# A change to a kernel

A Trainium2 kernel in raw Bass. Each change is traced through the code before it is run; then its result is given, and at the end why.

## The inputs

From the reference program:

~~~python
kernel_name = 'mk_seq_preln_d1_jaxref_r8_d4a0fb'
~~~

The reference program's inputs, by name, type and shape:

~~~text
L0_attn_x: float32 [2, 1024, 128]
L0_attn_Wq: float32 [512, 128]
L0_attn_Wk: float32 [512, 128]
L0_attn_Wv: float32 [1024, 128]
L0_attn_Wg: float32 [1024, 128]
L0_attn_Wo: float32 [128, 1024]
L0_attn_gn_weight: float32 [1024]
L0_attn_gn_bias: float32 [1024]
L0_ffn_centroids: float32 [8, 128]
L0_ffn_ln_g: float32 [8, 128]
L0_ffn_ln_b: float32 [8, 128]
L0_ffn_W1: float32 [8, 128, 512]
L0_ffn_b1: float32 [8, 512]
L0_ffn_W2: float32 [8, 512, 128]
L0_ffn_b2: float32 [8, 128]
~~~

## The kernel

This version passes the check below. Parts that the changes do not touch are left out, as marked.

~~~python
from contextlib import ExitStack
import numpy as np
import concourse.bass as bass
from concourse import mybir
F32 = mybir.dt.float32
F32R = mybir.dt.float32r
I32 = mybir.dt.int32
U32 = mybir.dt.uint32
ALU = mybir.AluOpType
ACT = mybir.ActivationFunctionType
AX = mybir.AxisListType
ds = bass.ds
P = 128
B, T, HID = 2, 1024, 128
H, D, V = 8, 64, 128
NC = T // P
HP = H // 2
E, F = 8, 512
FC = F // P
EPS = 1e-5
NTOK = B * T
NT = NTOK // P
SLOTS = NT + E - 1
RING = 4
LOADS = 8
ROW = 2 * HID + 8
ROWS = E * NTOK + (SLOTS - NT) * P
_at = 0
def _col(n):
    global _at
    _at += n
    return slice(_at - n, _at)
C_ID = _col(P)
C_COS = _col(NC * D)
C_SIN = _col(NC * D)
C_EPS = _col(NC * H)
C_KCOS = _col(NC * H * D // 2)
C_KSIN = _col(NC * H * D)
C_MASK = _col(P)
C_TRI = _col(P)
C_SLOT = _col(SLOTS)
C_SLOT_ROW = _col(SLOTS)
C_BASE = _col(E)
C_FIRST = _col(E)
C_STEP = _col(E * NT)
C_TOK = _col(NT)
C_ONES = _col(P)
C_ALL = _at
def constants():
# ... lines 50 to 65 left out
    c[:, C_MASK] = i[None, :] >= i[:, None]
    c[:, C_TRI] = i[:, None] < i[None, :]
    c[:, C_SLOT] = np.arange(SLOTS)
    c[:, C_SLOT_ROW] = P * np.arange(SLOTS)
# ... lines 70 to 76 left out
def preln_retention_moe_kernel(nc, x_in, wqkvg_in, wo_in, gn_in, cen_in, lng_in, lnb_in,
                               w1_in, b1_in, w2_in, b2_in, const_in, out):
    ctx = ExitStack()
    with ctx:
        def sb(name, shape, dt=F32):
            return ctx.enter_context(nc.sbuf_tensor(name, shape, dt))
        def sem(name):
            return ctx.enter_context(nc.semaphore(name))
        bucket = nc.dram_tensor("bucket", (ROWS, ROW), F32, kind="Internal").ap()
        cst = sb("cst", [P, C_ALL])
        x_all = sb("x_all", [P, B, NC, HID])
        w_raw = sb("w_raw", [P, 3072])
# ... lines 89 to 113 left out
        x2 = sb("x2", [P, B, HID])
# ... lines 115 to 131 left out
        bankA, bankB, bankC, bankD = [ctx.enter_context(nc.psum_tensor(f"bank{c}", [P, 512], F32)) for c in "ABCD"]
        ring = [bankA, bankD, bankB, bankC]
        bankU = [[ctx.enter_context(nc.psum_tensor(f"bankU{b}{par}", [P, 512], F32)) for par in range(2)] for b in range(B)]
        route = sb("route", [P, 128])
        best, first = [route[:, 2 * k:2 * k + 2] for k in range(2)]
        eq, chosen, before, placed = [route[:, 16 + 16 * k:32 + 16 * k].rearrange("p (b e) -> p b e", b=B) for k in range(4)]
# ... lines 138 to 154 left out
        b1_cur = sb("b1_cur", [P, RING, FC])
        ident = cst[:, C_ID]
        cos_t = cst[:, C_COS].rearrange("p (n d) -> p n d", d=D)
        sin_t = cst[:, C_SIN].rearrange("p (n d) -> p n d", d=D)
        kcos_t = cst[:, C_KCOS].rearrange("p (n h d) -> p n h d", n=NC, h=H)
        ksin_t = cst[:, C_KSIN].rearrange("p (n m) -> p n m", n=NC)
        eps_t = cst[:, C_EPS].rearrange("p (n h) -> p n h", n=NC)
        mask_t = cst[:, C_MASK].unsqueeze(1).broadcast_to([P, HP, P])
        def rotated(n, i):
            if i % 2 == 0:
                return rot_q[:, i // 2, :]
            return rot_k[:, ds(n % 2, 1), i // 2, :].rearrange("p a m -> p (a m)")
        def rotated_at(odd, i):
            return rot_k[:, odd, i // 2, :] if i % 2 else rot_q[:, i // 2, :]
# ... lines 169 to 192 left out
        wo_mm, x2_done = sem("wo_mm"), sem("x2_done")
        z_var, z_rstd, z_nb, z2_done, rn_done, rs_done = (sem(n) for n in ("z_var", "z_rstd", "z_nb", "z2_done", "rn_done", "rs_done"))
        cen_mm, cen_done = sem("cen_mm"), sem("cen_done")
        x2T_mm, x2T_done, lg_mm, lg_done = sem("x2T_mm"), sem("x2T_done"), sem("lg_mm"), sem("lg_done")
# ... lines 197 to 212 left out
        def _(sp):
            def load_experts():
                sp.dma_start(w1[:, :], w1_in).then_inc(w1_in_sem, 16)
                sp.dma_start(w2[:, :, :, :], w2_in).then_inc(w2_in_sem, 16)
                sp.dma_start(b1[:, :], b1_in).then_inc(b_in[0], 16)
                sp.dma_start(b2_rep[:, :], b2_in.partition_broadcast(P)).then_inc(b_in[1], 16)
            def load_keys_table(n0, n1, done):
                for cols in (C_KCOS, C_KSIN):
                    w = (cols.stop - cols.start) // NC
                    s = slice(cols.start + n0 * w, cols.start + n1 * w)
                    sp.dma_start(cst[:, s], const_in[:, s]).then_inc(done, 16)
            x_rows = x_in.rearrange("b (n p) d -> p b n d", p=P)
            for b in range(B):
                sp.dma_start(x_all[:, b, 0:2, :], x_rows[:, b, 0:2, :]).then_inc(x_in_sem[0], 16)
            sp.dma_start(cst[:, C_ID], const_in[:, C_ID]).then_inc(id_in, 16)
            for i in range(3):
                sp.dma_start(w_raw[:, 1024 * i:1024 * i + 1024], wqkvg_in[:, 1024 * i:1024 * i + 1024]).then_inc(w_in[i], 16)
            sp.dma_start(cst[:, P:C_KCOS.start], const_in[:, P:C_KCOS.start]).then_inc(c_in[0], 16)
            load_keys_table(0, 1, c_in[0])
            for b in range(B):
                sp.dma_start(x_all[:, b, 2:NC, :], x_rows[:, b, 2:NC, :]).then_inc(x_in_sem[1], 16)
            sp.dma_start(cst[:, C_MASK.start:C_ALL], const_in[:, C_MASK.start:C_ALL]).then_inc(c_in[1], 16)
            sp.dma_start(gn[:, :, :], gn_in).then_inc(small_in, 16)
            sp.dma_start(cen[:, :], cen_in).then_inc(small_in, 16)
# ... lines 237 to 245 left out
                if n == 2:
                    load_experts()
                sp.dma_start(blocks[:, :, n, :], fill_row.broadcast_to([P, E, 2 * ROW])).then_inc(fill_in[n], 16)
            sp.dma_start(bucket[E * NTOK:ROWS, :].rearrange("(k p) c -> p k c", p=P),
                         fill_row[:, :, 0:ROW].broadcast_to([P, SLOTS - NT, ROW])).then_inc(fill_in[NC - 1], 16)
            sp.wait_ge(plan_done, 1)
            for b in range(B):
                sp.wait_ge(pay_out[b], 16 * NC)
            for k in range(SLOTS):
                if k >= LOADS:
                    sp.wait_ge(e_out[(k - LOADS) % RING], 16 * ((k - LOADS) // RING + 1))
                r = sp.value_load(row_i[0:1, k:k + 1], min_val=0, max_val=ROWS - P)
                sp.dma_start(erow[:, k % LOADS, :], bucket[ds(r, P), :]).then_inc(e_in[k % LOADS], 16)
        @block.gpsimd
        def _(pool):
            chain = {"base": 0, "n": 0}
            def link(ins):
                chain["n"] += 1
                ins.then_inc(pool_chain, 1)
                pool.wait_ge(pool_chain, chain["base"] + chain["n"])
            pool.memset(half_row[:, :], -0.5).then_inc(pool_init, 1)
            pool.memset(fill[:, :], 1.0).then_inc(filled, 1)
            pool.memset(rows[:, :, :], 0.0).then_inc(pool_init, 1)
            pool.wait_ge(pool_init, 2)
            last_row = pool.to_reg(ROWS - 1)
            last_token = pool.to_reg(NTOK - 1)
            def rstd(out_ap, in_ap):
                return pool.tensor_tensor(out_ap, in_ap, half_row[:, 0:in_ap.shape[1]], ALU.pow)
            def rstd_heads(n, b):
                pool.wait_ge(u_var, 2 * n + b + 1)
                link(rstd(rs_u[:, b, :], ve_u[:, b, :]))
                pool.tensor_tensor(nb_u[:, b, :], mean_u[:, b, :], rs_u[:, b, :], ALU.mult).then_inc(u_rstd, 1)
            def rotate(n, i):
                pool.wait_ge(rot_mul, 4 * n + i + 1)
                pool.tensor_tensor(rotated(n, i), rotated(n, i), rot_sin[:, i % 2, :], ALU.add).then_inc(rot_add, 1)
            def gate(n, j):
                pool.wait_ge(za_done, 4 * n + j + 1)
                y = yT[:, 2 * j:2 * j + 2, :].rearrange("p h n -> p (h n)")
                pool.tensor_tensor(y, y, sg[:, ds(n % 2, 1), 2 * j:2 * j + 2, :].rearrange("p a h n -> p (a h n)"),
                                   ALU.mult).then_inc(y_done, 1)
            def name_rows(n):
                pool.tensor_copy(rows[:, :, 2 * HID:2 * HID + 1].rearrange("p b c -> p (b c)").bitcast(U32),
                                 cst[:, C_TOK][:, ds(n * B, B)]).then_inc(id_done, 1)
            def rows_ready(n):
                pool.wait_ge(to_row_done, n + 1)
                pool.wait_ge(rn_done, n + 1)
                pool.wait_ge(rs_done, n + 1)
                pool.wait_ge(id_done, n + 1)
            def to_bucket():
                for b in range(B):
                    pool.indirect_dma_start(out=bucket, in_=rows[:, b, :], in_offset=None,
                                            out_offset=bass.IndirectOffsetOnAxis(ap=to_row[:, b:b + 1], axis=0),
                                            bounds_check=last_row, oob_is_err=False).then_inc(pay_out[b], 16)
            def rstd_tokens(n):
                pool.wait_ge(z_var, n + 1)
                rstd(rs_z, tmp_z[2]).then_inc(z_rstd, 1)
                pool.wait_ge(z_rstd, 2 * n + 1)
                link(pool.tensor_tensor(pool_z, rs_z, rs_z, ALU.mult))
                link(pool.tensor_tensor(pool_z, pool_z, var_z, ALU.mult))
                link(pool.tensor_tensor(pool_z, pool_z, eps_x[:, 0:B], ALU.add))
                rstd(rs2_z, pool_z).then_inc(z_rstd, 1)
            def add_rows(n, stored):
                if stored:
                    for b in range(B):
                        pool.wait_ge(pay_out[b], 16 * n)
                name_rows(n)
                pool.wait_ge(z2_done, n + 1)
                pool.tensor_tensor(rows[:, :, 0:HID], x2[:, :, :], z2[:, :, :], ALU.add).then_inc(rs_done, 1)
            def step(n, prev2, prev):
                if prev:
                    gate(n - 1, 0)
                    gate(n - 1, 1)
                for i in range(4):
                    rotate(n + 1, i)
                if prev:
                    gate(n - 1, 2)
                    if prev2:
                        rows_ready(n - 2)
                    gate(n - 1, 3)
                if prev2:
                    to_bucket()
                rstd_heads(n, 0)
                rstd_heads(n, 1)
                if prev:
                    rstd_tokens(n - 1)
                    add_rows(n - 1, prev2)
            def last_step():
                n = NC - 1
                for j in range(4):
                    gate(n - 1, j)
                rstd_heads(n, 0)
                rstd_heads(n, 1)
                rows_ready(n - 2)
                to_bucket()
                rstd_tokens(n - 1)
                add_rows(n - 1, True)
                gate(n, 2)
                pool.wait_ge(fill_in[n - 1], 16)
                rows_ready(n - 1)
                to_bucket()
                rstd_tokens(n)
                add_rows(n, True)
                pool.wait_ge(fill_in[n], 32)
                rows_ready(n)
                to_bucket()
            def rstd_x(i, c):
                pool.wait_ge(x_var, i + 1)
                link(rstd(rs_x[:, c], ve_x[:, c]))
                pool.tensor_tensor(nb_x[:, c], mean_x[:, c], rs_x[:, c], ALU.mult).then_inc(x_nb, 1)
            rstd_x(0, slice(0, 2 * B))
            for i in range(4):
                rotate(0, i)
            rstd_x(1, slice(2 * B, NT))
            step(0, False, False)
            step(1, False, True)
            for n in range(NC - 2):
                pool.wait_ge(fill_in[n], 16)
            links = 3 + 2
            base = chain["n"]
            with pool.Fori(2, NC - 2) as n:
                chain.update(base=(n - 2) * links + base, n=0)
                step(n, True, True)
                assert chain["n"] == links, chain["n"]
            chain.update(base=(NC - 4) * links + base, n=0)
            step(NC - 2, True, True)
            last_step()
            for k in range(SLOTS):
                pool.wait_ge(eo_done, k + 1)
                pool.wait_ge(e_in[k % LOADS], 16 * (k // LOADS + 1))
                pool.indirect_dma_start(out=out.rearrange("b t d -> (b t) d"), in_=eout[:, k % RING, :], in_offset=None,
                                        out_offset=bass.IndirectOffsetOnAxis(
                                            ap=erow[:, k % LOADS, 2 * HID:2 * HID + 1].bitcast(U32), axis=0),
                                        bounds_check=last_token, oob_is_err=False).then_inc(e_out[k % RING], 16)
            for j in range(RING):
                pool.wait_ge(e_out[j], 16 * len(range(j, SLOTS, RING)))
        @block.scalar
        def _(act):
            def normalise_x(n):
                if isinstance(n, int) and n == 0:
                    act.wait_ge(x_nb, 1)
                else:
                    act.wait_ge(xT_mm, n)
                for b in range(B):
                    a = act.activation(xn[:, b, :], x_all[:, b, ds(n, 1), :].rearrange("p a d -> p (a d)"), ACT.Identity,
                                       scale=rs_x[:, ds(n * B + b, 1)], bias=nb_x[:, ds(n * B + b, 1)])
                a.then_inc(xn_done, 1)
            def x_high(n):
                act.wait_ge(xT_mm, n + 1)
                act.activation(xT_hi[:, :, :].rearrange("p b t -> p (b t)"), bankU[0][1][:, 0:B * P], ACT.Copy).then_inc(xT_hi_done, 1)
            def normalise_heads(n, b, heads):
                act.wait_ge(u_rstd, 2 * n + b + 1)
                for h in heads:
                    a = act.activation(z[:, b, h * V:(h + 1) * V], bankU[b][h % 2][:, (h // 2) * V:(h // 2 + 1) * V], ACT.Identity,
                                       scale=rs_u[:, b, h:h + 1], bias=nb_u[:, b, h:h + 1])
                return a
            def open_gate(n, prev2):
                for j in range(4):
                    act.wait_ge(g_mm, 4 * n + j + 1)
                    if prev2:
                        act.wait_ge(y_done, 4 * n - 7 + j)
                    act.activation(sg[:, ds(n % 2, 1), 2 * j:2 * j + 2, :].rearrange("p a h n -> p (a h n)"),
                                   ring[j][:, :], ACT.Silu).then_inc(sg_done, 1)
            def weigh_heads(n, j):
                act.wait_ge(zT_mm, 4 * n + 1 + j)
                for h in (2 * j, 2 * j + 1):
                    a = act.activation(yT[:, h, :], bankU[j // 2][j % 2][:, (h % 2) * 256:(h % 2) * 256 + 256], ACT.Identity,
                                       scale=gn[:, 0, h:h + 1], bias=gn[:, 1, h:h + 1])
                a.then_inc(za_done, 1)
            def copy_x2(n, bank):
                act.wait_ge(x2T_mm, n + 1)
                act.activation(x2T[:, :, :].rearrange("p b t -> p (b t)"), bank[:, 0:B * P], ACT.Copy).then_inc(x2T_done, 1)
            def copy_logits(n, bank):
                act.wait_ge(lg_mm, n + 1)
                act.activation(logit[:, :, :].rearrange("p b e -> p (b e)"), bank[:, 256:256 + B * E], ACT.Copy).then_inc(lg_done, 1)
            def copy_v(n, i, done):
                act.wait_ge(v_mm, 4 * n + i + 1)
                act.activation(v_sb[:, i // 2, 512 * (i % 2):512 * (i % 2) + 512], ring[i][:, :], ACT.Copy).then_inc(done, 1)
            def copy_qk(n, half):
                for i in (2 * half, 2 * half + 1):
                    act.wait_ge(qkT_mm, 4 * n + i + 1)
                    act.activation(qkT[:, i, :], ring[i][:, :], ACT.Copy).then_inc(qkT_done[half], 1)
            def step(n, prev, next2):
                if prev:
                    for j in range(4):
                        weigh_heads(n - 1, j)
                open_gate(n + 1, prev)
                if next2:
                    normalise_x(n + 2)
                normalise_heads(n, 0, range(H)).then_inc(z_done, 1)
                if not prev:
                    x_high(n + 2)
                normalise_heads(n, 1, range(HP))
# ... lines 438 to 448 left out
            def last_step():
                n = NC - 1
                for j in range(4):
                    weigh_heads(n - 1, j)
                normalise_heads(n, 0, range(H)).then_inc(z_done, 1)
                copy_x2(n - 1, bankB)
                normalise_heads(n, 1, range(0, H, 2)).then_inc(z_done, 1)
                copy_logits(n - 1, bankB)
                for j in range(4):
                    weigh_heads(n, j)
                copy_x2(n, bankB)
                copy_logits(n, bankB)
# ... lines 461 to 485 left out
            def fetch_weights(k):
                j = k % RING
                e = act.value_load(expert_i[0:1, k:k + 1], min_val=0, max_val=E - 1)
                act.activation(w1_cur[:, j % 2, :], w1[:, ds(e * F, F)], ACT.Copy)
                act.activation(b1_cur[:, j, :], b1[:, ds(e * FC, FC)], ACT.Copy).then_inc(w1_done, 1)
                act.activation(w2_cur[:, j, :], w2[:, :, :, :].rearrange("p e c d -> p (e c d)")[:, ds(e * F, F)],
                               ACT.Copy).then_inc(w2_done, 1)
# ... lines 493 to 500 left out
        def _(pe):
            def split3(out_ap, l_hi, l_lo, r_hi, r_lo):
                pe.matmul(out_ap, l_hi, r_hi, start=True, stop=False)
                pe.matmul(out_ap, l_hi, r_lo, start=False, stop=False)
                return pe.matmul(out_ap, l_lo, r_hi, start=False, stop=True)
            def x_turn(n):
                pe.wait_ge(xn_done, n + 1)
                for b in range(B):
                    mm = pe.transpose(bankU[0][1][:, b * P:(b + 1) * P], xn[:, b, :], ident)
                mm.then_inc(xT_mm, 1)
            def project_qk(n, free, values):
                pe.wait_ge(xT_lo_done, n + 1)
                for i in range(4):
                    pe.wait_ge(free, values[i])
                    s = slice(1024 + 512 * (i % 2), 1536 + 512 * (i % 2))
                    split3(ring[i][:, :], xT_hi[:, i // 2, :], xT_lo[:, i // 2, :], w_hi[:, s], w_lo[:, s]).then_inc(qk_mm, 1)
            def project_g(n, prev3):
                pe.wait_ge(xT_lo_done, n + 1)
                for j in range(4):
                    if not (isinstance(n, int) and n == 0):
                        pe.wait_ge(rot_mul, 4 * n + j + 1)
                        if j == 0 and prev3:
                            pe.wait_ge(rank_read, n - 2)
                    for c in (2 * j, 2 * j + 1):
                        s = slice(c * P, (c + 1) * P)
                        mm = split3(ring[j][:, (c % 2) * 256:(c % 2) * 256 + 256], w_hi[:, s], w_lo[:, s],
                                    xT_hi[:, :, :].rearrange("p b t -> p (b t)"), xT_lo[:, :, :].rearrange("p b t -> p (b t)"))
                    mm.then_inc(g_mm, 1)
# ... lines 529 to 543 left out
            def turn_z(n, logits_read, has_x):
                pe.wait_ge(z_done, 2 * n + 2)
                if isinstance(n, int) and n == NC - 1:
                    pe.wait_ge(z_dve, 1)
                for j in range(4):
                    if j == 0 and logits_read is not None:
                        pe.wait_ge(lg_done, logits_read)
                    if j == 1 and has_x:
                        pe.wait_ge(xT_lo_done, n + 3)
                    for h in (2 * j, 2 * j + 1):
                        for b in range(B):
                            c = (h % 2) * 256 + b * P
                            mm = pe.transpose(bankU[j // 2][j % 2][:, c:c + P], z[:, b, h * V:(h + 1) * V], ident)
                    mm.then_inc(zT_mm, 1)
            def turn_qk(n, odd):
                for i in range(4):
                    pe.wait_ge(rot_add, 4 * n + i + 1)
                    pe.wait_ge(v_low_done if i < 2 else v_high_done, 2 * n + i % 2 + 1)
                    for p in range(HP):
                        mm = pe.transpose(ring[i][:, p * P:(p + 1) * P], rotated_at(odd, i)[:, p * P:(p + 1) * P], ident)
                    mm.then_inc(qkT_mm, 1)
            def rank_tokens(n, bank):
                pe.wait_ge(chosen_done, n + 1)
                o = bank[:, 0:B * E]
                pe.matmul(o, cst[:, C_TRI], chosen.rearrange("p b e -> p (b e)"), start=True, stop=False)
                pe.matmul(o, cst[:, C_ONES], before.rearrange("p b e -> p (b e)"), start=False, stop=True).then_inc(rank_mm, 1)
            def scores(n, b):
                pe.wait_ge(qkT_done[b], 2 * n + 2)
                for h in range(H):
                    par, p = h % 2, h // 2
                    q = qkT[par * D:(par + 1) * D, 2 * b, p * P:(p + 1) * P]
                    k = qkT[par * D:(par + 1) * D, 2 * b + 1, p * P:(p + 1) * P]
                    mm = pe.matmul(ring[2 * b + par][:, p * P:(p + 1) * P], k, q, start=True, stop=True)
                    if h >= H - 2:
                        mm.then_inc(sc_mm, 1)
            def project_out_pair(n, j):
                if j == 2:
                    pe.wait_ge(y_done, 4 * n + 1)
                else:
                    pe.wait_ge(y_dve, min(j, 2) + 1)
                for h in (2 * j, 2 * j + 1):
                    for b in range(B):
                        mm = pe.matmul([bankC, bankU[0][0]][b][:, 0:HID], yT[:, h, b * P:(b + 1) * P], wo[:, h, :],
                                       start=(h == 0), stop=(h == H - 1))
                return mm
            def project_out(n):
                pe.wait_ge(y_done, 4 * n + 4)
                for b in range(B):
                    for h in range(H):
                        mm = pe.matmul(bankA[:, b * HID:(b + 1) * HID], yT[:, h, b * P:(b + 1) * P], wo[:, h, :],
                                       start=(h == 0), stop=(h == H - 1))
                mm.then_inc(wo_mm, 1)
            def retain(n, b, prev):
                pe.wait_ge(sc_done, 4 * n + 2 * b + 2)
                if prev:
                    pe.wait_ge(za_done, 4 * n - 2 + 2 * b)
                    pe.wait_ge(st_done, 2 * n - 1 + b)
                if prev:
                    for p in range(HP):
                        for par in range(2):
                            hs = slice(par * D, (par + 1) * D)
                            pe.matmul(bankU[b][par][:, p * V:(p + 1) * V], qkT[hs, 2 * b, p * P:(p + 1) * P],
                                      state[hs, b, p * V:(p + 1) * V], start=p == 0, stop=False, skip_group_check=True)
                for p in range(HP):
                    for par in range(2):
                        h = 2 * p + par
                        mm = pe.matmul(bankU[b][par][:, p * V:(p + 1) * V], prob[:, b, par, p * P:(p + 1) * P],
                                       v_sb[:, b, h * V:(h + 1) * V], start=not prev, stop=True, skip_group_check=True)
                mm.then_inc(u_mm, 1)
            def update_state(n, b, odd):
                pe.wait_ge(sg_done, 4 * n + 7 + b)
                for h in range(H):
                    par, p = h % 2, h // 2
                    mm = pe.matmul([bankB, bankC][b][par * D:(par + 1) * D, p * V:(p + 1) * V],
                                   rotated_at(odd, 2 * b + 1)[:, h * D:(h + 1) * D], v_sb[:, b, h * V:(h + 1) * V], start=True, stop=True)
                mm.then_inc(st_mm, 1)
            def turn_x2(n, bank):
                pe.wait_ge(x2_done, n + 1)
                for b in range(B):
                    mm = pe.transpose(bank[:, b * P:(b + 1) * P], x2[:, b, :], ident)
                mm.then_inc(x2T_mm, 1)
            def logits(n, bank):
                pe.wait_ge(x2T_done, n + 1)
                for b in range(B):
                    mm = pe.matmul(bank[:, 256 + b * E:256 + (b + 1) * E], x2T[:, b, :], centred[:, :], start=True, stop=True)
                mm.then_inc(lg_mm, 1)
            def step(n, odd, prev2, prev, next2):
                scores(n, 0)
                scores(n, 1)
                if prev:
                    turn_z(n - 1, n - 1 if prev2 else None, True)
                project_qk(n + 1, sc_done, [4 * n + i + 1 for i in range(4)])
                if prev2:
                    pe.wait_ge(rot_mul, 4 * n + 5)
                    rank_tokens(n - 2, bankA)
                retain(n, 0, prev)
                project_g(n + 1, prev2)
                retain(n, 1, prev)
                if prev:
                    pe.wait_ge(sg_done, 4 * n + 5)
                    project_out(n - 1)
                update_state(n, 0, odd)
                update_state(n, 1, odd)
                if prev:
                    pe.wait_ge(z_done, 2 * n + 1)
                    turn_x2(n - 1, bankU[0][0])
                project_v(n + 1, prev, True)
                if prev:
                    logits(n - 1, bankU[0][0])
                if next2:
                    pe.wait_ge(z_done, 2 * n + 1)
                    x_turn(n + 2)
                turn_qk(n + 1, 1 - odd)
            def last_step():
                n = NC - 1
                scores(n, 0)
                scores(n, 1)
                turn_z(n - 1, n - 1, False)
                retain(n, 0, True)
                pe.wait_ge(sc_done, 4 * n + 4)
                rank_tokens(n - 2, bankC)
                retain(n, 1, True)
                pe.wait_ge(sc_done, 4 * n + 1)
                project_out(n - 1)
                pe.wait_ge(sc_done, 4 * n + 3)
                turn_x2(n - 1, bankB)
                logits(n - 1, bankB)
                turn_z(n, n - 1, False)
                rank_tokens(n - 1, bankA)
                pe.wait_ge(rank_read, n - 1)
                for j in range(4):
                    mm = project_out_pair(n, j)
                mm.then_inc(wo_mm, 1)
                pe.wait_ge(lg_done, n)
                turn_x2(n, bankB)
                logits(n, bankB)
            pe.wait_ge(id_in, 16)
            x_turn(0)
            pe.wait_ge(w_lo_done, 1)
            project_g(0, False)
            pe.wait_ge(w_lo_done, 2)
            project_qk(0, sg_done, [1, 2, 3, 4])
            pe.wait_ge(w_lo_done, 3)
            project_v(0, False, False)
            x_turn(1)
            turn_qk(0, 0)
            step(0, 0, False, False, True)
            pe.wait_ge(c_in[1], 16)
            pe.wait_ge(small_in, 64)
            pe.matmul(bankU[0][0][:, 256:256 + E], cst[:, C_ONES], cen[:, :], start=True, stop=True).then_inc(cen_mm, 1)
            pe.wait_ge(wo_in_sem, 16)
            pe.wait_ge(cen_done, 1)
            step(1, 1, False, True, True)
            with pe.Fori(1, NC // 2 - 1) as m:
                for odd in range(2):
                    step(2 * m + odd, odd, True, True, True)
            step(NC - 2, 0, True, True, False)
            last_step()
            pe.wait_ge(x2_done, NC)
            rank_tokens(NC - 1, bankA)
            for i, a in enumerate((before, chosen)):
                mm = pe.matmul(bankC[:, 0:E], cst[:, C_ONES], a[:, B - 1, :], start=(i == 0), stop=(i == 1))
            mm.then_inc(totals_mm, 1)
            pe.wait_ge(rank_read, NC)
            def turn_rows(k):
                pe.wait_ge(e_in[k % LOADS], 16 * (k // LOADS + 1))
                if k >= 2:
                    pe.wait_ge(exT_done, k - 1)
                pe.transpose([bankA, bankB][k % 2][:, 0:P], erow[:, k % LOADS, HID:2 * HID], ident).then_inc(ezT_mm, 1)
            def first_layer(k):
                pe.wait_ge(w1_done, k + 1)
                pe.wait_ge(exT_done, k + 1)
                if k >= 2:
                    pe.wait_ge(hid_done, k - 1)
                for c in range(FC):
                    mm = pe.matmul(bankU[0][k % 2][:, c * P:(c + 1) * P], w1_cur[:, k % 2, c * P:(c + 1) * P], exT[:, k % 2, :],
                                   start=True, stop=True)
                mm.then_inc(h_mm, 1)
            def second_layer(k):
                pe.wait_ge(w2_done, k + 1)
                last = k == SLOTS - 1
                if not last:
                    pe.wait_ge(hid_done, k + 1)
                if k >= 2:
                    pe.wait_ge(eo_done, k - 1)
                for c in range(FC):
                    if last:
                        pe.wait_ge(hid_part, c + 1)
                    mm = pe.matmul(bankU[1][k % 2][:, 0:HID], hidT[:, k % 2, c, :], w2_cur[:, k % RING, c * HID:(c + 1) * HID],
                                   start=(c == 0), stop=(c == FC - 1))
                mm.then_inc(y_mm, 1)
            turn_rows(0)
            turn_rows(1)
            for k in range(SLOTS):
                first_layer(k)
                if k + 2 < SLOTS:
                    turn_rows(k + 2)
                if k >= 1:
                    second_layer(k - 1)
            second_layer(SLOTS - 1)
        @block.vector
        def _(eng):
            chain = {"base": 0, "n": 0}
            def link(ins):
                chain["n"] += 1
                ins.then_inc(dve, 1)
                eng.wait_ge(dve, chain["base"] + chain["n"])
            def merge_stats(st, mean, tmp):
                eng.tensor_tensor(tmp[0], st[:, :, 1], st[:, :, 4], ALU.subtract)
                eng.tensor_tensor(tmp[1], st[:, :, 2], st[:, :, 5], ALU.add)
                link(eng.tensor_tensor(tmp[2], st[:, :, 1], st[:, :, 4], ALU.add))
                eng.tensor_scalar(mean, tmp[2], -0.5, None, ALU.mult)
                link(eng.tensor_tensor(tmp[0], tmp[0], tmp[0], ALU.mult))
                link(eng.scalar_tensor_tensor(out=tmp[1], in0=tmp[0], scalar=P / 4.0, in1=tmp[1], op0=ALU.mult, op1=ALU.add))
            def x_low(n):
                eng.wait_ge(xT_hi_done, n + 1)
                eng.tensor_tensor(xT_lo[:, :, :].rearrange("p b t -> p (b t)"), bankU[0][1][:, 0:B * P],
                                  xT_hi[:, :, :].rearrange("p b t -> p (b t)").bitcast(F32), ALU.subtract).then_inc(xT_lo_done, 1)
            def rotate(n, i):
                eng.wait_ge(qk_mm, 4 * n + i + 1)
                src = ring[i][:, :].rearrange("p (h s d) -> p h s d", h=H, s=2)
                dst = rotated(n, i).rearrange("p (h s d) -> p h s d", h=H, s=2)
                if i % 2:
                    cos = kcos_t[:, ds(n, 1), :, :].rearrange("p a h d -> p (a h) d").unsqueeze(2).broadcast_to([P, H, 2, D // 2])
                    sin = ksin_t[:, ds(n, 1), :].rearrange("p a (h s d) -> p (a h) s d", h=H, s=2)
                else:
                    cos = cos_t[:, ds(n, 1), :].rearrange("p a (s d) -> p a s d", s=2).broadcast_to([P, H, 2, D // 2])
                    sin = sin_t[:, ds(n, 1), :].rearrange("p a (s d) -> p a s d", s=2).broadcast_to([P, H, 2, D // 2])
                eng.tensor_tensor(dst, src, cos, ALU.mult)
                if i >= 2:
                    eng.wait_ge(rot_add, 4 * n + i - 1)
                eng.tensor_tensor(rot_sin[:, i % 2, :].rearrange("p (h s d) -> p h s d", h=H, s=2), src[:, :, ::-1, :], sin,
                                  ALU.mult).then_inc(rot_mul, 1)
            def head_stats(n, b):
                eng.wait_ge(u_mm, 2 * n + b + 1)
                for h in range(H):
                    ins = eng.bn_stats(st_u[:, b, h, :], bankU[b][h % 2][:, (h // 2) * V:(h // 2 + 1) * V])
                link(ins)
                merge_stats(st_u[:, b, :, :], mean_u[:, b, :], tmp_u)
                eng.scalar_tensor_tensor(out=ve_u[:, b, :], in0=tmp_u[1], scalar=1.0 / V,
                                         in1=eps_t[:, ds(n, 1), :].rearrange("p a h -> p (a h)"),
                                         op0=ALU.mult, op1=ALU.add).then_inc(u_var, 1)
            def gate(n, j):
                eng.wait_ge(za_done, 4 * n + j + 1)
                y = yT[:, 2 * j:2 * j + 2, :].rearrange("p h n -> p (h n)")
                eng.tensor_tensor(y, y, sg[:, n % 2, 2 * j:2 * j + 2, :].rearrange("p h n -> p (h n)"), ALU.mult).then_inc(y_dve, 1)
            def normalise_heads(n, b, heads):
                eng.wait_ge(u_rstd, 2 * n + b + 1)
                for h in heads:
                    ins = eng.tensor_scalar(z[:, b, h * V:(h + 1) * V], bankU[b][h % 2][:, (h // 2) * V:(h // 2 + 1) * V],
                                            rs_u[:, b, h:h + 1], nb_u[:, b, h:h + 1], ALU.mult, ALU.add)
                ins.then_inc(z_dve, 1)
            def state_add(n, b, has_prev):
                eng.wait_ge(st_mm, 2 * n + b + 1)
                bank = [bankB, bankC][b]
                if has_prev:
                    ins = eng.tensor_tensor(state[:, b, :], bank[:, :], state[:, b, :], ALU.add)
                else:
                    ins = eng.tensor_copy(state[:, b, :], bank[:, :])
                ins.then_inc(st_done, 1)
            def copy_v(n, i, done):
                eng.wait_ge(v_mm, 4 * n + i + 1)
                eng.tensor_copy(v_sb[:, i // 2, 512 * (i % 2):512 * (i % 2) + 512], ring[i][:, :]).then_inc(done, 1)
            def copy_qk(n):
                for i in range(2):
                    eng.wait_ge(qkT_mm, 4 * n + i + 1)
                    eng.tensor_copy(qkT[:, i, :], ring[i][:, :]).then_inc(qkT_done[0], 1)
            def per_token(ap, n):
                return ap.unsqueeze(2).broadcast_to([P, B, n])
            def place_tokens(n, bank, stored=False):
                if stored:
                    for b in range(B):
                        eng.wait_ge(pay_out[b], 16 * n)
                eng.wait_ge(rank_mm, n + 1)
                eng.tensor_tensor(placed, bank[:, 0:B * E].rearrange("p (b e) -> p b e", b=B), chosen,
                                  ALU.mult).then_inc(rank_read, 1)
                eng.wait_ge(rank_read, n + 1)
                with nc.allow_low_precision(reason="a sum of whole numbers below 2 ** 24, one of them not zero"):
                    eng.tensor_reduce(to_row[:, :], placed, AX.X, ALU.add).then_inc(to_row_done, 1)
            def choose(n):
                eng.wait_ge(lg_done, n + 1)
                link(eng.tensor_tensor(before[:, 0, :], before[:, 1, :], chosen[:, 1, :], ALU.add))
                link(eng.tensor_reduce(best, logit[:, :, :], AX.X, ALU.max))
                link(eng.tensor_tensor(eq, logit[:, :, :], per_token(best, E), ALU.is_ge))
                link(eng.tensor_tensor(eq, eq, cst[:, C_FIRST].unsqueeze(1).broadcast_to([P, B, E]), ALU.mult))
                link(eng.tensor_reduce(first, eq, AX.X, ALU.max))
                link(eng.tensor_tensor(chosen, eq, per_token(first, E), ALU.is_equal))
                eng.tensor_tensor(before[:, 1, :], before[:, 0, :], chosen[:, 0, :], ALU.add).then_inc(chosen_done, 1)
                eng.wait_ge(chosen_done, n + 1)
            def mask_scores(n):
                for i in range(4):
                    eng.wait_ge(sc_mm, 4 * n + i + 1)
                    eng.tensor_tensor(prob[:, i // 2, i % 2, :].rearrange("p (h n) -> p h n", h=HP),
                                      ring[i][:, :].rearrange("p (h n) -> p h n", h=HP), mask_t, ALU.mult).then_inc(sc_done, 1)
            def token_stats(n):
                eng.wait_ge(x2_done, n + 1)
                for b in range(B):
                    ins = eng.bn_stats(st_z[:, b, :], x2[:, b, :])
                link(ins)
                merge_stats(st_z, mean_z, tmp_z)
                eng.tensor_scalar(var_z, tmp_z[1], 1.0 / P, None, ALU.mult)
                eng.tensor_scalar(tmp_z[2], tmp_z[1], 1.0 / P, EPS, ALU.mult, ALU.add).then_inc(z_var, 1)
            def add_residual(n):
                eng.wait_ge(wo_mm, n + 1)
                eng.tensor_tensor(x2[:, :, :], x_all[:, :, ds(n, 1), :].rearrange("p b a d -> p b (a d)"),
                                  bankA[:, 0:B * HID].rearrange("p (b d) -> p b d", b=B), ALU.add).then_inc(x2_done, 1)
            def add_last_residual(n):
                eng.wait_ge(wo_mm, n + 1)
                for b in range(B):
                    ins = eng.tensor_tensor(x2[:, b, :], x_all[:, b, n, :], [bankC, bankU[0][0]][b][:, 0:HID], ALU.add)
                ins.then_inc(x2_done, 1)
            def normalise_tokens(n):
                eng.wait_ge(z_rstd, 2 * n + 1)
                for b in range(B):
                    ins = eng.tensor_scalar(z2[:, b, :], x2[:, b, :], mean_z[:, b:b + 1], rs_z[:, b:b + 1], ALU.add, ALU.mult)
                ins.then_inc(z2_done, 1)
            def scale_rows(n, stored):
                eng.wait_ge(z2_done, n + 1)
                if stored:
                    for b in range(B):
                        eng.wait_ge(pay_out[b], 16 * n)
                eng.wait_ge(z_rstd, 2 * n + 2)
                for b in range(B):
                    ins = eng.tensor_scalar(rows[:, b, HID:2 * HID], z2[:, b, :], rs2_z[:, b:b + 1], None, ALU.mult)
                ins.then_inc(rn_done, 1)
            def step(n, prev2, prev, next2):
                mask_scores(n)
                for i in range(4):
                    rotate(n + 1, i)
                if prev2:
                    place_tokens(n - 2, bankA)
                head_stats(n, 0)
                head_stats(n, 1)
                if prev:
                    add_residual(n - 1)
                    token_stats(n - 1)
                state_add(n, 0, prev)
                state_add(n, 1, prev)
                if prev:
                    normalise_tokens(n - 1)
                copy_v(n + 1, 0, v_low_done)
                copy_v(n + 1, 1, v_low_done)
                if not prev:
                    copy_v(n + 1, 2, v_high_done)
                    copy_v(n + 1, 3, v_high_done)
                if prev:
                    scale_rows(n - 1, prev2)
                if next2:
                    x_low(n + 2)
                if prev:
                    choose(n - 1)
                else:
                    copy_qk(n + 1)
            def last_step():
                n = NC - 1
                mask_scores(n)
                head_stats(n, 0)
                head_stats(n, 1)
                place_tokens(n - 2, bankC)
                add_residual(n - 1)
                token_stats(n - 1)
                normalise_heads(n, 1, range(1, H, 2))
                choose(n - 1)
                gate(n, 0)
                normalise_tokens(n - 1)
                gate(n, 1)
                place_tokens(n - 1, bankA, True)
                scale_rows(n - 1, True)
                gate(n, 3)
                add_last_residual(n)
                token_stats(n)
                choose(n)
                normalise_tokens(n)
                scale_rows(n, True)
                place_tokens(n, bankA, True)
            def x_stats(i, n0, n1):
                eng.wait_ge(x_in_sem[i], 16 * B)
                for n in range(n0, n1):
                    for b in range(B):
                        ins = eng.bn_stats(st_x[:, n * B + b, :], x_all[:, b, n, :])
                link(ins)
                c = slice(n0 * B, n1 * B)
                merge_stats(st_x[:, c, :], mean_x[:, c], [t[:, c] for t in tmp_x])
                eng.tensor_scalar(ve_x[:, c], tmp_x[1][:, c], 1.0 / P, EPS, ALU.mult, ALU.add).then_inc(x_var, 1)
            eng.memset(eps_x, EPS)
            link(eng.memset(route[:, :], 0.0))
            x_stats(0, 0, 2)
            for i in range(3):
                eng.wait_ge(w_hi_done, i + 1)
                s = slice(1024 * i, 1024 * i + 1024)
                eng.tensor_tensor(w_lo[:, s], w_raw[:, s], w_hi[:, s].bitcast(F32), ALU.subtract).then_inc(w_lo_done, 1)
                if i == 0:
                    x_low(0)
            eng.wait_ge(c_in[0], 48)
            eng.wait_ge(c_in[1], 16)
            eng.tensor_copy(before[:, 1, :], cst[:, C_BASE])
            for i in range(4):
                rotate(0, i)
            x_stats(1, 2, NC)
            x_low(1)
            eng.wait_ge(k_in[0], 32)
            step(0, False, False, True)
            eng.wait_ge(cen_mm, 1)
            eng.scalar_tensor_tensor(out=centred[:, :], in0=bankU[0][0][:, 256:256 + E], scalar=-1.0 / HID, in1=cen[:, :],
# ... lines 948 to 960 left out
            link(eng.tensor_tensor(over, bankC[0:1, 0:E].unsqueeze(2).broadcast_to([1, E, NT]),
                                   cst[0:1, C_STEP].rearrange("p (e j) -> p e j", e=E), ALU.is_gt))
            link(eng.tensor_reduce(ntile, over, AX.X, ALU.add))
            link(eng.tensor_tensor_scan(tile_end, ntile, zero8, 0.0, ALU.add, ALU.add))
            link(eng.tensor_tensor(below, tile_end.unsqueeze(1).broadcast_to([1, SLOTS, E]),
                                   cst[0:1, C_SLOT].unsqueeze(2).broadcast_to([1, SLOTS, E]), ALU.is_le))
            eng.tensor_tensor(below2, below[:, :, 0:E - 1], ntile[:, 0:E - 1].unsqueeze(1).broadcast_to([1, SLOTS, E - 1]), ALU.mult)
            link(eng.tensor_reduce(passed, below, AX.X, ALU.add))
            eng.tensor_reduce(begun, below2, AX.X, ALU.add)
            link(eng.tensor_scalar(home, passed, float(E - 1), float(NTOK), ALU.min, ALU.mult))
            link(eng.scalar_tensor_tensor(out=ahead, in0=begun, scalar=-float(P), in1=cst[0:1, C_SLOT_ROW], op0=ALU.mult, op1=ALU.add))
            link(eng.tensor_tensor(row_i[:, :], ahead, home, ALU.add))
            eng.tensor_scalar(expert_i[:, :], passed, float(E - 1), None, ALU.min).then_inc(plan_done, 1)
            eng.wait_ge(b_in[1], 16)
            def take_rows(k):
                e = eng.value_load(expert_i[0:1, k:k + 1], min_val=0, max_val=E - 1)
                eng.wait_ge(ezT_mm, k + 1)
                eng.tensor_scalar(exT[:, k % 2, :], [bankA, bankB][k % 2][:, 0:P], lng[:, ds(e, 1)], lnb[:, ds(e, 1)],
                                  ALU.mult, ALU.add).then_inc(exT_done, 1)
                if k >= RING:
                    eng.wait_ge(eo_done, k - 3)
                eng.wait_ge(e_in[k % LOADS], 16 * (k // LOADS + 1))
                eng.tensor_tensor(resid[:, k % RING, :], erow[:, k % LOADS, 0:HID], b2_rep[:, ds(e * HID, HID)],
                                  ALU.add).then_inc(resid_done, 1)
            def hidden(k):
                eng.wait_ge(w1_done, k + 1)
                if k >= 2:
                    eng.wait_ge(y_mm, k - 1)
                eng.wait_ge(h_mm, k + 1)
                for c in range(FC):
                    ins = eng.tensor_scalar(hidT[:, k % 2, c, :], bankU[0][k % 2][:, c * P:(c + 1) * P],
                                            b1_cur[:, k % RING, c:c + 1], 0.0, ALU.add, ALU.max)
                    if k == SLOTS - 1:
                        ins.then_inc(hid_part, 1)
                if k < SLOTS - 1:
                    ins.then_inc(hid_done, 1)
            def finish(k):
                eng.wait_ge(y_mm, k + 1)
                eng.wait_ge(resid_done, k + 1)
                if k >= RING:
                    eng.wait_ge(e_out[k % RING], 16 * (k // RING))
                eng.tensor_tensor(eout[:, k % RING, :], bankU[1][k % 2][:, 0:HID], resid[:, k % RING, :], ALU.add).then_inc(eo_done, 1)
# ... lines 1003 to 1012 left out
def kernel(L0_attn_x, L0_attn_Wq, L0_attn_Wk, L0_attn_Wv, L0_attn_Wg, L0_attn_Wo, L0_attn_gn_weight, L0_attn_gn_bias,
# ... lines 1014 to 1016 left out
    def a(v):
        return np.asarray(v)
# ... lines 1019 to 1034 left out
    args = [nc.dram_tensor(f"in_{n}", v.shape, mybir.dt.from_np(v.dtype), kind="ExternalInput").ap() for n, v in ins.items()]
    out = nc.dram_tensor("out", (B, T, HID), F32, kind="ExternalOutput").ap()
# ... lines 1037 to 1040 left out
~~~

## The check

Each version is built for the chip and then run in the instruction-level simulator with its race detector on. The run must end, and the outputs must be finite and agree with the reference within bounds. A version can fail by a data race, a semaphore race, a deadlock, NaN or inf, wrong values, a read of memory that it has not written, or a refusal by the build. The simulator fills memory that was never written with NaN and refuses most reads of bytes that still belong to an earlier tile.

## Change 1, to the kernel above

~~~diff
--- before.py
+++ after.py
@@ -338,8 +338,8 @@
                 rows_ready(n - 2)
                 to_bucket()
                 rstd_tokens(n - 1)
+                gate(n, 2)
                 add_rows(n - 1, True)
-                gate(n, 2)
                 pool.wait_ge(fill_in[n - 1], 16)
                 rows_ready(n - 1)
                 to_bucket()
@@ -654,6 +654,9 @@
                     pe.wait_ge(z_done, 2 * n + 1)
                     x_turn(n + 2)
                 turn_qk(n + 1, 1 - odd)
+            def spare_matmuls(count):
+                for _ in range(count):
+                    pe.matmul(bankD[:, 0:P], ident, cst[:, C_TRI], start=True, stop=True)
             def last_step():
                 n = NC - 1
                 scores(n, 0)
@@ -666,8 +669,11 @@
                 pe.wait_ge(sc_done, 4 * n + 1)
                 project_out(n - 1)
                 pe.wait_ge(sc_done, 4 * n + 3)
+                spare_matmuls(2)
                 turn_x2(n - 1, bankB)
+                spare_matmuls(2)
                 logits(n - 1, bankB)
+                spare_matmuls(5)
                 turn_z(n, n - 1, False)
                 rank_tokens(n - 1, bankA)
                 pe.wait_ge(rank_read, n - 1)
@@ -675,8 +681,11 @@
                     mm = project_out_pair(n, j)
                 mm.then_inc(wo_mm, 1)
                 pe.wait_ge(lg_done, n)
+                spare_matmuls(2)
                 turn_x2(n, bankB)
+                spare_matmuls(2)
                 logits(n, bankB)
+                spare_matmuls(7)
             pe.wait_ge(id_in, 16)
             x_turn(0)
             pe.wait_ge(w_lo_done, 1)
@@ -705,6 +714,7 @@
                 mm = pe.matmul(bankC[:, 0:E], cst[:, C_ONES], a[:, B - 1, :], start=(i == 0), stop=(i == 1))
             mm.then_inc(totals_mm, 1)
             pe.wait_ge(rank_read, NC)
+            spare_matmuls(34)
             def turn_rows(k):
                 pe.wait_ge(e_in[k % LOADS], 16 * (k // LOADS + 1))
                 if k >= 2:
@@ -849,6 +859,7 @@
                                   bankA[:, 0:B * HID].rearrange("p (b d) -> p b d", b=B), ALU.add).then_inc(x2_done, 1)
             def add_last_residual(n):
                 eng.wait_ge(wo_mm, n + 1)
+                eng.wait_ge(rs_done, n)
                 for b in range(B):
                     ins = eng.tensor_tensor(x2[:, b, :], x_all[:, b, n, :], [bankC, bankU[0][0]][b][:, 0:HID], ALU.add)
                 ins.then_inc(x2_done, 1)
~~~

### Trace

1. Hunks in order.
   - Pool `last_step`: `gate(n, 2)` moves above `add_rows(n - 1, True)`. It touches yT, sg, za_done, y_done; add_rows touches rows, x2, z2, pay_out, id_done, z2_done, rs_done.
   - PE: new `spare_matmuls(count)`, writing `bankD[:, 0:P]` from `ident` and `cst[:, C_TRI]`.
   - PE `last_step`: calls of 2, 2, 5, then 2, 2, 7.
   - PE after `pe.wait_ge(rank_read, NC)`: a call of 34.
   - DVE `add_last_residual`: new `eng.wait_ge(rs_done, n)`.

2. Moved gate, n = 7: can it wait for ever? It needs za_done 31, from Act's `weigh_heads(7, 2)`, which needs zT_mm 31 from PE's `turn_z(7, 6, False)`. That follows `logits(6, bankB)`, needing x2T_done 7, then x2_done 7, then wo_mm 7, then y_done 28. The four `gate(6, j)` at the head of Pool's last_step supply the 28. `turn_z(7)` also needs z_done 16 and z_dve 1, both resting on u_rstd 16, which Pool's two `rstd_heads` give before the gate. Act's `copy_logits(6)` precedes weigh_heads(7, ·) and needs only lg_mm 7. Nothing in this chain needs rs_done 7 or id_done 7.

3. DVE side of the same question: before `gate(7, 0)` it runs place_tokens(5, bankC), add_residual(6), token_stats(6), normalise_heads and choose(6). Its normalise_tokens(6) waits z_rstd 13, incremented by `rstd_tokens(6)`, still ahead of the moved gate. z2_done 7 then follows and releases add_rows(6). No cycle appears.

4. y_done counting: Pool alone increments it. After four gates of step 6 it is 28; the moved gate makes it 29, the value of `pe.wait_ge(y_done, 4 * n + 1)` for j == 2. The order of increments is unchanged.

5. What did the old position order? Formerly y_done 29 came after Pool's add in add_rows(6), so wo_mm 8 implied that the read of x2 and z2 was over. Now wo_mm 8 can arrive while `pool.tensor_tensor(rows[:, :, 0:HID], x2, z2, ALU.add)` is still pending, and add_last_residual(7) overwrites x2. Is that open? The added `eng.wait_ge(rs_done, n)` waits for 7. add_rows(0) makes rs_done 1, so add_rows(6) makes it 7, attached to the very add that reads x2 and z2. It stands before both x2 writes, and normalise_tokens(7), which overwrites z2, comes later on DVE. Closed for both buffers.

6. Can the new wait hang or be met by the wrong increment? rs_done 7 needs pay_out 96 from six to_bucket calls (0 to 5, the last just above) and z2_done 7, given earlier on DVE. The eighth increment needs z2_done 8, which comes after this wait. Only Pool increments rs_done, so the wait has one meaning.

7. Other state once guarded by the gate position: rows. `scale_rows(7, True)` waits pay_out 112 itself; to_bucket(6) still stands behind rows_ready(6), which waits rs_done 7, id_done 7, rn_done 7 and to_row_done 7. For tmp_z and var_z, scale_rows(6) waits z_rstd 14 before token_stats(7) rewrites them. The gate adds no link, so pool_chain counts hold.

8. Spare matmuls: does anyone still read bankD? It is ring[1]. scores(7, 0) writes it and mask_scores reads it with increment 30 of sc_done. PE's `pe.wait_ge(sc_done, 4 * n + 3)`, value 31, and retain(7, 1)'s 32 precede the first spare call. The earlier qkT copy of ring[1] is covered by qkT_done[0] 16 in scores(7, 0).

9. Later printed uses of banks: bankB for x2T and logits, bankA and bankC for ranks and totals, bankC and bankU for output, bankU for heads and experts, bankA and bankB for turn_rows. None touches bankD. The Trainium skill's PSUM page says collisions and first_mm clearing are per bank × quadrant, so open groups elsewhere keep their bits; no call lies inside one anyway. Whether DVE's and Act's left-out lines touch bankD is not printed.

10. Operands: ident and C_TRI are fp32 [128, 128] in SBUF, the output 128 fp32 columns of one bank. PE waited id_in 16 and c_in[1] 16 long before, so no unwritten bytes. The helper is defined in the PE body, visible to last_step and the call of 34. The result is never read.

11. Forecast: the riskiest new access is DVE's overwrite of x2 against Pool's delayed add, and `eng.wait_ge(rs_done, n)` closes it with the exact count. The bankD writes are closed by sc_done 31. No fault was found; the version should pass.

Verdict before the run: it passes the check (chance of passing: 94 in 100).

### Result

The version passed the check.

## Why change 1 passed

A near version failed with a data race:

~~~text
RaceCondition: Single-core race (core 0)
WRITE(x2) without proper synchronization with prior op READ(x2) which is Pool instruction #166, but this WRITE is only synchronized with Pool instructions through #164.
Prior Instruction I-743 :  PL TensorTensor wait:S[z2_done]>=7 out=[dt.float32@rows_set:[[528, 128], [264, 2], [1, 128]]] in=[dt.float32@x2_set:[[256, 128], [1, 256]], dt.float32@z2_set:[[256, 128], [1, 256]]] op=AluOpType.add  update:S[rs_done]++1
Current Instruction I-4453 : DVE TensorTensor wait:S[wo_mm]>=8 out=[dt.float32@x2_set:[[256, 128], [1, 128]]] in=[dt.float32@x_all_set+896:[[2048, 128], [1, 128]], dt.float32@bankC_set:[[512, 128], [1, 128]]] op=AluOpType.add 
~~~

From that version to this one:

~~~diff
--- before.py
+++ after.py
@@ -860,4 +860,5 @@
             def add_last_residual(n):
                 eng.wait_ge(wo_mm, n + 1)
+                eng.wait_ge(rs_done, n)
                 for b in range(B):
                     ins = eng.tensor_tensor(x2[:, b, :], x_all[:, b, n, :], [bankC, bankU[0][0]][b][:, 0:HID], ALU.add)
~~~

The weak point is `x2`. Moving `gate(n, 2)` above `add_rows(n - 1, True)` lets Pool raise y_done to 29 before its add reads x2 and z2 for step 6. That count releases `project_out_pair(7, 2)`, so wo_mm can reach 8 and `add_last_residual(7)` can overwrite x2 while the read is pending.

In the kernel before the change the gate stood after the add on Pool's queue, so y_done 29, and through it wo_mm 8, also covered the add. The near version has the moved gate but lacks `eng.wait_ge(rs_done, n)`. Its message names this pair: the DVE write with `wait:S[wo_mm]>=8`, against Pool #166, the add that updates rs_done, with synchronisation only through #164, likely the moved gate.

The added line waits for rs_done 7. add_rows(0) gives 1, so add_rows(6) gives 7, carried by the very add that reads x2. The wait closes no cycle: that add needs z2_done 7 and pay_out 96, both independent of the wait. The rule comes from the code and the message: before one engine overwrites what another engine reads, a wait must cover that reader's own completion.

The spare matmuls write only `bankD`, whose last printed reader, `mask_scores(7)`, gave sc_done 30 before PE waited for 31.

The trace in hindsight. Step 5 decided it: it asked what the gate's old place had ordered, found the x2 overwrite against the add, and closed it with rs_done 7. The near version's message names that same pair. The counts hold on recount: y_done 29, za_done and zT_mm 31, z_rstd 13 and 14, pay_out 96 and 112, rs_done 7, sc_done 30, 31 and 32. Step 9 left open whether unprinted DVE or Act lines touch bankD; the pass settles that for the checker, not for a chip, which was not run.

To carry over. When an instruction that signals is moved ahead of another on the same queue, list the reads that its signal used to cover, and check that each later overwrite of those bytes still stands behind a wait that covers the reader's own completion, for example on a semaphore raised by the reader itself, at the exact count.
